# A change to a kernel

A Trainium2 kernel in raw Bass. Each change is traced through the code before it is run; then its result is given, and at the end why.

## The inputs

From the reference program:

~~~python
kernel_name = 'mk_decoder_postln_d2_seqx_r4_7a1782'
~~~

The reference program's inputs, by name, type and shape:

~~~text
x: float32 [32, 100, 256]
ctx_1024: float32 [32, 361, 256]
L0_attn_Wq: float32 [256, 512]
L0_attn_bq: float32 [512]
L0_attn_Wk: float32 [256, 512]
L0_attn_bk: float32 [512]
L0_attn_Wv: float32 [256, 512]
L0_attn_bv: float32 [512]
L0_attn_Wo: float32 [512, 256]
L0_attn_bo: float32 [256]
L0_xattn_Wq_c: float32 [256, 256]
L0_xattn_bq_c: float32 [256]
L0_xattn_Wk_s: float32 [256, 256]
L0_xattn_bk_s: float32 [256]
L0_xattn_Wv_s: float32 [256, 256]
L0_xattn_bv_s: float32 [256]
L0_xattn_Wq_s: float32 [256, 256]
L0_xattn_bq_s: float32 [256]
L0_xattn_Wk_c: float32 [256, 256]
L0_xattn_bk_c: float32 [256]
L0_xattn_Wv_c: float32 [256, 256]
L0_xattn_bv_c: float32 [256]
L0_xattn_Wg: float32 [256, 512]
L0_xattn_bg: float32 [256]
L0_ffn_gate_w: float32 [256, 64]
L0_ffn_gate_b: float32 [64]
L0_ffn_w1: float32 [64, 256, 1024]
L0_ffn_b1: float32 [64, 1024]
L0_ffn_w2: float32 [64, 1024, 256]
L0_ffn_b2: float32 [64, 256]
L1_attn_W_kqv: float32 [256, 768]
L1_attn_m: float32 [16, 1, 1]
L1_xattn_Wq: float32 [256, 256]
L1_xattn_bq: float32 [256]
L1_xattn_Wk: float32 [256, 256]
L1_xattn_bk: float32 [256]
L1_xattn_Wv: float32 [256, 256]
L1_xattn_bv: float32 [256]
L1_xattn_Wo: float32 [256, 256]
L1_xattn_bo: float32 [256]
L1_xattn_rel_k_table: float32 [65, 16]
L1_xattn_rel_v_table: float32 [65, 16]
L1_ffn_w_gate: float32 [768, 256]
L1_ffn_w_up: float32 [768, 256]
L1_ffn_w_down: float32 [256, 768]
~~~

## The kernel

This version passes the check below. Parts that the changes do not touch are left out, as marked.

~~~python
from contextlib import ExitStack
import concourse.bass as bass
from concourse import mybir
F32 = mybir.dt.float32
U32 = mybir.dt.uint32
ALU = mybir.AluOpType
ACT = mybir.ActivationFunctionType
AX = mybir.AxisListType
P = 128
LN_EPS = 1e-5
ROUND = 12582912.0
TINY = 1e-12
# ... lines 13 to 20 left out
    def sb(self, name, shape, dt=F32):
        return self.ctx.enter_context(self.nc.sbuf_tensor(f"{self.stage}_{name}", shape, dt))
    def ps(self, name, shape, dt=F32):
        return self.ctx.enter_context(self.nc.psum_tensor(f"{self.stage}_{name}", shape, dt))
    def sem(self, name):
        self.sems.append(self.nc.alloc_semaphore(name=f"{self.stage}_{name}"))
        return self.sems[-1]
class Chain:
    def __init__(self, eng, sem, per):
        self.eng, self.sem, self.per, self.n, self.turn = eng, sem, per, 0, 0
    def start(self, turn):
        self.turn, self.n = turn, 0
# ... lines 33 to 38 left out
def at(x, i):
    v = x[:, bass.ds(i, 1)]
    return v.rearrange("p a b -> p (a b)") if len(v.shape) == 3 else v.rearrange("p a b c -> p (a b) c")
class Turn:
    def __init__(self, i, parity, half):
        self.i, self.parity, self.half = i, parity, half
# ... lines 45 to 47 left out
    def within(self, n):
        return not isinstance(self.i, int) or 0 <= self.i < n
def turns(eng, body, first, loop_from, loop_to, last):
    for i in range(first, loop_from):
        body(Turn(i, i % 2, i // 2))
    with eng.Fori(0, (loop_to - loop_from) // 2) as j:
        for k in range(2):
            i = loop_from + k
            body(Turn(2 * j + i, i % 2, j + i // 2))
    for i in range(loop_to, last):
        body(Turn(i, i % 2, i // 2))
class Round:
# ... lines 60 to 64 left out
    def half(self, n):
        return self.round * (self.period // n) + self.phase // n
    def within(self, n):
        return not isinstance(self.i, int) or 0 <= self.i < n
# ... lines 69 to 79 left out
    S, B, _ = stats.shape
# ... lines 81 to 109 left out
def linear_attention(nc, io, keep):
    B, S, D = io["x"].shape
    E = io["L0_attn_Wq"].shape[1]
    KC, EC = D // P, E // P
    G = 4
    TURNS = B // G
    N = G * S
    y_nat = keep["y"]
    with ExitStack() as ctx:
# ... lines 119 to 130 left out
        xT = m.sb("xT", [P, 2, KC, N])
# ... lines 132 to 137 left out
        den = m.sb("den", [S, G])
# ... lines 139 to 339 left out
def mutual_attention(nc, io, keep):
    B, S, D = io["x"].shape
    L = io["ctx_1024"].shape[1]
    KC = D // P
# ... lines 344 to 346 left out
    SCALE = float(D) ** -0.5
    y_nat, mean, rstd = keep["y"], keep["mean"], keep["rstd"]
    with ExitStack() as ctx:
# ... lines 350 to 366 left out
        ctx_T = m.sb("ctx_T", [P, 2, KC, L])
        xn = m.sb("xn", [S, 2, D])
        xT = m.sb("xT", [P, KC, S])
# ... lines 370 to 417 left out
        s_ctx = [m.sem(f"context{v}_loaded") for v in range(2)]
        s_xn = m.sem("rows_normalised")
# ... lines 420 to 536 left out
        def _(dve):
# ... lines 538 to 553 left out
            def turn(t):
                prev, b, nxt = t + -1, t, t + 1
                if nxt.within(B):
                    for n, out in enumerate((xn[:, nxt.parity, :], at(y_nat, nxt.i))):
                        last = nc.vector.tensor_scalar(out, at(y_nat, nxt.i), mean[:, bass.ds(nxt.i, 1)],
                                                       rstd[:, bass.ds(nxt.i, 1)], ALU.subtract, ALU.mult)
                        last.then_inc((s_xn, s_xn_kept)[n], 1)
# ... lines 561 to 565 left out
                if nxt.within(B):
# ... lines 567 to 574 left out
                    nc.vector.tensor_scalar(nmx1[:], mx1[:], -SCALE, None, ALU.mult).then_inc(s_mx1, 1)
# ... lines 576 to 578 left out
                    nc.vector.tensor_scalar(nmx2[:], mx2[:], -SCALE, None, ALU.mult).then_inc(s_mx2, 1)
# ... lines 580 to 596 left out
                if prev.within(B):
                    dve.wait_ge(s_out, prev.i + 2)
                    dve.wait_ge(s_xn_kept, prev.i + 1)
                    nc.vector.tensor_tensor(at(y_nat, prev.i), ps_out, at(y_nat, prev.i), ALU.add).then_inc(s_sum, 1)
                    dve.wait_ge(s_sum, prev.i + 1)
                    nc.vector.bn_stats(at(keep["stats"], prev.i), at(y_nat, prev.i)).then_inc(s_stats, 1)
            turns(dve, turn, -1, 1, B - 1, B + 1)
        @block.tensor
        def _(pe):
            def mm(out, lhsT, rhs, k, n, start=None, stop=None):
                return nc.tensor.matmul(out, lhsT, rhs, start=(k == 0) if start is None else start,
                                        stop=(k == n - 1) if stop is None else stop)
# ... lines 609 to 626 left out
            pe.sem_inc(s_y, 2)
            pe.sem_inc(s_s2, 2)
            pe.sem_inc(s_p1T, 1)
            pe.sem_inc(s_t, 1)
            pe.sem_inc(s_out, 1)
            def turn(t):
                prev, b, nxt = t + -1, t, t + 1
                v, vn = b.parity, nxt.parity
                if nxt.within(B):
                    pe.wait_ge(s_xn, nxt.i + 1)
# ... lines 637 to 670 left out
                if nxt.within(B):
# ... lines 672 to 675 left out
                    pe.wait_ge(s_ctx[vn], 32 * nxt.half + 32)
# ... lines 677 to 679 left out
                    mm(ps_s1[0:S, 0:L], rows[:], sel_c[:], 1, 2).then_inc(s_s1, 1)
# ... lines 681 to 706 left out
def routed_ffn(nc, io, keep):
    B, S, D = io["x"].shape
    E, _, H = io["L0_ffn_w1"].shape
    KC, HC = D // P, H // P
    TOP, CAP = 3, P
    G = 4
    GROUPS = B // G
    FAR = 1 << 17
    y_nat, mean, rstd = keep["y"], keep["mean"], keep["rstd"]
    x_rows = nc.dram_tensor("moe_x_rows", (B * S + CAP, D), F32, kind="Internal").ap()
    y_rows = [nc.dram_tensor(f"moe_y_rows{v}", (B * S + CAP, D), F32, kind="Internal").ap() for v in range(2)]
    DEEP = 4
    table = nc.dram_tensor("moe_table", (CAP * E, 2), U32, kind="Internal").ap()
    with ExitStack() as ctx:
        m = Names(nc, ctx, "moe")
        ident = m.sb("ident", [P, P])
        before = m.sb("before", [S, S])
# ... lines 724 to 759 left out
        w2 = m.sb("w2", [P, DEEP, HC, D])
# ... lines 761 to 772 left out
        sem = m.sem
# ... lines 774 to 793 left out
        s_stats, s_took = sem("stats_ready"), sem("waits_taken")
        block = ctx.enter_context(nc.Block())
        @block.sync
        def _(sp):
# ... lines 798 to 805 left out
            sp.dma_start(y_rows[1][0:B * S].rearrange("(r p) d -> p r d", p=P),
                         zeros[:].unsqueeze(1).to_broadcast([P, B * S // P, D])).then_inc(s_spare, 16)
# ... lines 808 to 818 left out
            for e in range(DEEP):
                sp.dma_start(w1[:, e], io["L0_ffn_w1"][e].rearrange("(c p) h -> p c h", p=P)).then_inc(s_w1[e], 16)
                sp.dma_start(w2[:, e], io["L0_ffn_w2"][e].rearrange("(c p) d -> p c d", p=P)).then_inc(s_w2[e], 16)
                sp.dma_start(b2[:, e], io["L0_ffn_b2"][e].partition_broadcast(P)).then_inc(s_b2[e], 16)
            def keep_rows(g):
                sp.wait_ge(s_xg, g.i + 1)
                sp.sem_inc(s_took, 1)
# ... lines 826 to 841 left out
        def _(pool):
# ... lines 843 to 859 left out
            def route(g):
                v = g.parity
                pool.wait_ge(s_slots, g.i + 1)
                pool.sem_inc(s_took, 1)
# ... lines 864 to 874 left out
            def gather(t):
                v = t.parity
                pool.wait_ge(s_xeT, t.i + 1)
                pool.sem_inc(s_took, 1)
                nc.gpsimd.tensor_copy(place[:, v:v + 1], at(places, t.i)[:, 0:1]).then_inc(s_col, 1)
                pool.wait_ge(s_col, t.i + 1)
                pool.sem_inc(s_took, 1)
# ... lines 882 to 884 left out
            def add(t):
                v = t.parity
                if not isinstance(t.i, int) or t.i > 1:
                    pool.wait_ge(s_added[v], 16 * t.half)
                    pool.sem_inc(s_took, 1)
                nc.gpsimd.tensor_copy(place_out[:, v:v + 1], at(places, t.i)[:, 0:1]).then_inc(s_col_out, 1)
                pool.wait_ge(s_ye_sb, t.i + 3)
                pool.sem_inc(s_took, 1)
                pool.wait_ge(s_col_out, t.i + 1)
                pool.sem_inc(s_took, 1)
# ... lines 895 to 928 left out
        def _(pe):
            def mm(out, lhsT, rhs, k, n):
                return nc.tensor.matmul(out, lhsT, rhs, start=(k == 0), stop=(k == n - 1))
            pe.wait_ge(s_w, 16 * 3)
            pe.wait_ge(s_const, 10)
            pe.sem_inc(s_h, 4)
            pe.sem_inc(s_ye, 2)
            pe.sem_inc(s_xeT, 2)
# ... lines 937 to 965 left out
            def rowsT(e):
                v = e.phase % 2
                pe.wait_ge(s_xe[v], 16 * e.half(2) + 16)
# ... lines 969 to 998 left out
        def _(dve):
# ... lines 1000 to 1002 left out
            dve.sem_inc(s_ye_sb, 2)
            dve.sem_inc(s_yb, 2)
            dve.sem_inc(s_hot_pos, 1)
            dve.sem_inc(s_earlier, 1)
            def route(t):
                g, nxt, far = t, t + 1, t + 2
                if far.within(GROUPS):
                    if not isinstance(far.i, int) or far.i > 1:
                        dve.wait_ge(s_xg_out[far.parity], 32 * far.half)
# ... lines 1012 to 1016 left out
                if nxt.within(GROUPS):
# ... lines 1018 to 1022 left out
                    dve.sem_inc(s_took, 1)
# ... lines 1024 to 1027 left out
                    dve.sem_inc(s_took, 1)
# ... lines 1029 to 1045 left out
                if g.within(GROUPS):
# ... lines 1047 to 1056 left out
                    nc.vector.tensor_tensor(logit[:], top_v[:, v, :, 0:TOP],
                                            top_v[:, v, :, 0:1].to_broadcast([S, G, TOP]), ALU.subtract).then_inc(s_logit, 1)
# ... lines 1059 to 1065 left out
                    if not isinstance(g.i, int) or g.i > 1:
                        dve.wait_ge(s_scat[v], g.half * (16 * G * TOP))
                    nc.vector.tensor_copy(slot_u[:, v], slot[:])
                    nc.vector.tensor_copy(entry[:, v, :, :, 0], row_f[:].unsqueeze(2).to_broadcast([S, G, TOP]))
                    nc.vector.tensor_tensor(entry[:, v, :, :, 1].bitcast(F32), expd[:],
                                            recs[:].unsqueeze(2).to_broadcast([S, G, TOP]), ALU.mult).then_inc(s_slots, 1)
# ... lines 1072 to 1080 left out
            def expert(t):
# ... lines 1082 to 1089 left out
                if not isinstance(t.i, int) or t.i > 1:
                    dve.wait_ge(s_added[v], 16 * t.half(2))
# ... lines 1092 to 1096 left out
            for g in range(GROUPS):
# ... lines 1098 to 1101 left out
                for b in range(g * G, (g + 1) * G):
                    nc.vector.bn_stats(keep["stats"][:, b, :], y_nat[:, b, :]).then_inc(s_stats, 1)
# ... lines 1104 to 1114 left out
def causal_heads(nc, io, keep):
    B, S, D = io["x"].shape
    NH = io["L1_attn_m"].shape[0]
    HD = D // NH
    KC = D // P
    HC = NH // KC
# ... lines 1121 to 1123 left out
    HALF = NH // 2
    RING = 4
    SCALE = float(D) ** -0.5
    LOW = -1e30
    y_nat, mean, rstd = keep["y"], keep["mean"], keep["rstd"]
    with ExitStack() as ctx:
# ... lines 1130 to 1136 left out
        parity = m.sb("parity", [P, 2])
        ident = m.sb("ident", [P, P])
        xn = m.sb("xn", [S, RING, D])
        xT = m.sb("xT", [P, KC, S])
        qT = m.sb("qT", [P, KC, S])
# ... lines 1142 to 1163 left out
        sem = m.sem
        s_w, s_const, s_head, s_ones = sem("weights"), sem("constants"), sem("head_masks"), sem("values_preset")
        s_rel, s_bias, s_par = sem("distances"), sem("bias_table"), sem("parity_masks")
        s_xn, s_xT, s_xT_sb = sem("rows_normalised"), sem("xT_transposed"), sem("xT_stored")
        s_k, s_q, s_q_sb, s_k_sb = sem("k_projected"), sem("q_projected"), sem("q_stored"), sem("k_spread")
        s_v, s_v_sb = sem("values"), sem("values_stored")
        s_s, s_sc, s_mx = sem("scores"), sem("scores_biased"), sem("maxima")
# ... lines 1171 to 1183 left out
        def _(pool):
# ... lines 1185 to 1201 left out
            def turn(t):
                for h in range(2):
                    half = slice(h * HALF, (h + 1) * HALF)
# ... lines 1205 to 1210 left out
        def _(act):
            act.sem_inc(s_p, 2)
# ... lines 1213 to 1218 left out
            def weights(b, h):
                half = slice(h * HALF, (h + 1) * HALF)
                act.wait_ge(s_low, 2 * b.i + (h + 1))
                act.wait_ge(s_t, 2 * b.i + (h + 1))
                nc.scalar.activation(prob[:, half], low[:, half], ACT.Exp).then_inc(s_p, 1)
            def turn(t):
# ... lines 1225 to 1231 left out
                if far.within(B):
                    act.wait_ge(s_xT, far.i + 1)
                    nc.scalar.copy(xT[:], ps_xT).then_inc(s_xT_sb, 1)
# ... lines 1235 to 1243 left out
                if far.within(B):
                    act.wait_ge(s_q, far.i + 1)
                    nc.scalar.copy(qT[:], ps_q).then_inc(s_q_sb, 1)
# ... lines 1247 to 1253 left out
        def _(dve):
            dve.wait_ge(s_head, 3)
            nc.vector.reduce_sum(parity[:], in_head[:].rearrange("p (j e) -> p e j", e=2), AX.X).then_inc(s_par, 1)
            dve.sem_inc(s_att, 1)
            def biased(b, h):
                half = slice(h * HALF, (h + 1) * HALF)
                dve.wait_ge(s_s, b.i + 1)
# ... lines 1261 to 1267 left out
                nc.vector.reduce_max(mx[:, half], sc[:, half], AX.X).then_inc(s_mx, 1)
            def turn(t):
# ... lines 1270 to 1282 left out
                if prev.within(B):
                    dve.wait_ge(s_att, prev.i + 2)
                    nc.vector.tensor_tensor(at(y_nat, prev.i), att[:].rearrange("p h d -> p (h d)"),
                                            xn[:, prev.phase, :], ALU.add).then_inc(s_sum, 1)
                if far.within(B):
                    if not isinstance(far.i, int) or far.i >= RING:
                        dve.wait_ge(s_sum, far.i - (RING - 1))
                    nc.vector.tensor_scalar(xn[:, far.phase, :], at(y_nat, far.i), mean[:, bass.ds(far.i, 1)],
                                            rstd[:, bass.ds(far.i, 1)], ALU.subtract, ALU.mult).then_inc(s_xn, 1)
                if prev.within(B):
                    dve.wait_ge(s_sum, prev.i + 1)
                    nc.vector.bn_stats(at(keep["stats"], prev.i), at(y_nat, prev.i)).then_inc(s_stats, 1)
# ... lines 1295 to 1299 left out
        def _(pe):
            def mm(out, lhsT, rhs, k, n):
                return nc.tensor.matmul(out, lhsT, rhs, start=(k == 0), stop=(k == n - 1))
            pe.wait_ge(s_w, 32)
            pe.wait_ge(s_const, 3)
            pe.sem_inc(s_t, 2)
            def scores(b):
# ... lines 1307 to 1317 left out
                last.then_inc(s_s, 1)
# ... lines 1319 to 1350 left out
            def turn(t):
                prev, b, nxt, far = t + -1, t, t + 1, t + 2
                if nxt.within(B):
                    scores(nxt)
                    for k in range(KC):
                        last = mm(ps_v, xT[:, k, :], w[:, k, 2 * D:3 * D], k, KC)
                    last.then_inc(s_v, 1)
                if far.within(B):
                    pe.wait_ge(s_xn, far.i + 1)
                    for c in range(KC):
                        last = nc.tensor.transpose(ps_xT[:, c, :], xn[:, far.phase, c * P:(c + 1) * P], ident[0:S, 0:S])
# ... lines 1362 to 1379 left out
def relative_cross(nc, io, keep):
    B, S, D = io["x"].shape
    L = io["ctx_1024"].shape[1]
    N_REL, HD = io["L1_xattn_rel_k_table"].shape
    REACH = N_REL // 2
    ND = 2 * REACH
    NH = D // HD
    KC = D // P
    HC = NH // KC
# ... lines 1389 to 1391 left out
    NEAR = S + REACH - 1
    LEFT = S - 1 - REACH
    RW = NEAR + S - 1
    PW = REACH + NEAR
    FAR = LEFT + 1
    PAIRS = NH // 2
    QUAD = P // (2 * HD)
    GROUPS = NH // QUAD
    TILE = 2 * HD
    SCALE = float(HD) ** -0.5
    y_nat, mean, rstd = keep["y"], keep["mean"], keep["rstd"]
    r_rows = nc.dram_tensor("rel_scores", (2, S, NH, RW), F32, kind="Internal").ap()
    p_rows = nc.dram_tensor("rel_weights", (2, S, NH, PW), F32, kind="Internal").ap()
    with ExitStack() as ctx:
# ... lines 1406 to 1409 left out
        bo = m.sb("bo", [S, D])
        last_v = m.sb("last_v", [R, 1, HD])
        tabT = m.sb("tabT", [P, N_REL])
        tab_diff = m.sb("tab_diff", [P, ND])
        tabT_heads = m.sb("tabT_heads", [P, HC, ND])
# ... lines 1415 to 1419 left out
        in_head = m.sb("in_head", [P, HC])
        parity = m.sb("parity", [P, 2])
# ... lines 1422 to 1424 left out
        pick = m.sb("pick", [P, 2, P])
        swap = m.sb("swap", [P, 2, P])
        zeros = m.sb("zeros", [S, NH, RW - NEAR])
# ... lines 1428 to 1434 stand in the diff
        r_ext = m.sb("r_ext", [S, NH, NEAR])
        r_key = m.sb("r_key", [S, 2, NH, NEAR])
        nmx = m.sb("nmx", [S, NH])
# ... lines 1438 to 1440 left out
        by_dist = m.sb("by_dist", [S, NH, ND])
        distT = m.sb("distT", [P, PAIRS, S])
# ... lines 1443 to 1451 left out
        sem = m.sem
        s_w, s_const, s_head, s_zero = sem("weights"), sem("constants"), sem("head_masks"), sem("zeros_in_dram")
        s_tab, s_ready = sem("table_steps"), sem("tables_ready")
        s_ctx = [sem(f"context{v}_loaded") for v in range(2)]
        s_xn = sem("rows_normalised")
        s_job, s_job_sb = sem("banks_filled"), [sem(f"bank{v}_emptied") for v in range(2)]
        s_xb = sem("residual_ready")
        s_qh = sem("queries_spread")
        s_rpad = sem("distances_padded")
        s_rout, s_rkey = sem("distances_in_dram"), sem("distances_by_key")
        s_s, s_add, s_neg, s_p = sem("scores"), sem("scores_added"), sem("maxima_negated"), sem("weights_ready")
        s_t, s_t_sb, s_pv, s_att = sem("weights_transposed"), sem("weightsT_stored"), sem("values_summed"), sem("sums_kept")
        s_pout, s_pdist, s_far, s_far_sum = (sem("weights_in_dram"), sem("weights_by_distance"), sem("far_masked"),
                                             sem("far_summed"))
        s_stats, s_took = sem("stats_ready"), sem("waits_taken")
# ... lines 1467 to 1474 stand in the diff
        def bank(what):
# ... lines 1476 to 1492 stand in the diff
            n = NUMBER[what]
            eng.wait_ge(s_job_sb[n % 2], before(t, n, n % 2) + 1)
        def job(t, place):
            n = PLACES[place]
# ... lines 1497 to 1503 stand in the diff
        def group_before(t, g):
            return (t, g - 2) if g >= 2 else (t + -1, GROUPS + g - 2)
        @block.sync
        def _(sp):
            for n, tile in w.items():
                sp.dma_start(tile[:], io["L1_xattn_" + n].rearrange("(c p) d -> p c d", p=P)).then_inc(s_w, 16)
            for n, tile in cols.items():
                sp.dma_start(tile[:], io[f"L1_xattn_{n}_cols"]).then_inc(s_w, 16)
            sp.dma_start(bv[:], io["L1_xattn_bv"].partition_broadcast(R)).then_inc(s_w, 16)
            sp.dma_start(bo[:], io["L1_xattn_bo"].partition_broadcast(S)).then_inc(s_w, 16)
            sp.dma_start(last_v[:, 0, :], io["L1_xattn_rel_v_table"][N_REL - 1].partition_broadcast(R)).then_inc(s_w, 16)
            sp.dma_start(tab_v_last[:], io["L1_xattn_rel_v_table"][N_REL - 1].partition_broadcast(P)).then_inc(s_w, 16)
            for h in range(HC):
                sp.dma_start(tabT[h * HD:(h + 1) * HD, :], io["L1_xattn_rel_k_tableT"]).then_inc(s_w, 16)
            for h in range(2):
                sp.dma_start(tab_v[h * ND:(h + 1) * ND, :], io["L1_xattn_rel_v_table"][0:ND]).then_inc(s_w, 16)
            sp.wait_ge(s_const, 4)
            for v in range(2):
                sp.dma_start(r_rows[v, :, :, NEAR:RW], zeros[:]).then_inc(s_zero, 16)
                sp.dma_start(p_rows[v, :, :, 0:REACH], zeros[:, :, 0:REACH]).then_inc(s_zero, 16)
            sp.wait_ge(s_zero, 64)
            def store(b, g):
                sp.wait_ge(s_p, GROUPS * b.i + (g + 2))
# ... lines 1527 to 1542 stand in the diff
                        wait_filled(sp, t + -1, "d1")
                    sp.dma_start(by_dist[:], bass.AP(p_rows.tensor, p_rows[v].offset,
# ... lines 1545 to 1566 stand in the diff
            nc.gpsimd.memset(ident[:], 1.0).then_inc(s_const, 1)
            nc.gpsimd.memset(beyond[:], 1.0).then_inc(s_const, 1)
            nc.gpsimd.memset(zeros[:], 0.0).then_inc(s_const, 1)
            nc.gpsimd.memset(vals[:], 1.0).then_inc(s_const, 1)
# ... lines 1571 to 1575 left out
                                        fill=0.0, base=HD - 2 * HD * e, channel_multiplier=-1).then_inc(s_const, 1)
            nc.gpsimd.affine_select(out=ident[:], in_=ident[:], pattern=[[1, P]], compare_op=ALU.is_equal,
                                    fill=0.0, base=0, channel_multiplier=-1).then_inc(s_const, 1)
            nc.gpsimd.affine_select(out=beyond[:], in_=beyond[:], pattern=[[-1, FAR]], compare_op=ALU.is_ge,
# ... lines 1580 to 1586 stand in the diff
                        pool.wait_ge(s_far_sum, prev.i)
# ... lines 1588 to 1605 stand in the diff
            act.wait_ge(s_ready, 1)
            act.sem_inc(s_p, 1)
            def empty(t, place):
# ... lines 1609 to 1612 left out
                if what == "xT":
                    nc.scalar.copy(xT[:], two(what)).then_inc(s_job_sb[n % 2], 1)
                elif what in ("r0", "r1"):
                    h = int(what[1])
                    if h == 0 and (not isinstance(b.i, int) or b.i > 0):
                        act.wait_ge(s_rout, 16 * b.i)
                    nc.scalar.copy(r_ext[:, h * HC:(h + 1) * HC, LEFT:NEAR],
                                   bank(what)[0:S, 0:HC * ND].rearrange("p (h r) -> p h r", h=HC)).then_inc(s_job_sb[n % 2], 1)
                elif what in ("d0", "d1"):
                    h = int(what[1])
                    nc.scalar.copy(distT[:, h * PAIRS // 2:(h + 1) * PAIRS // 2, :], bank(what)[:, 0:PAIRS // 2 * S].rearrange(
                        "p (n s) -> p n s", n=PAIRS // 2)).then_inc(s_job_sb[n % 2], 1)
# ... lines 1625 to 1636 left out
            def weights(t, g, k):
                if not t.within(B):
                    return
                act.wait_ge(s_neg, PAIRS * t.i + (2 * g + k + 1))
# ... lines 1641 to 1649 left out
            def turn(t):
                for g in range(GROUPS):
# ... lines 1652 to 1655 left out
                    empty(t, 4 * g + 1)
                    transposed(pt, pg, 1)
                    weights(t, g, 1)
# ... lines 1659 to 1665 stand in the diff
            tab.start(0)
            dve.wait_ge(s_w, 16 * (4 + 2 + 4 + HC + 2))
            dve.wait_ge(s_head, 3)
            dve.wait_ge(s_const, 10)
            nc.vector.tensor_scalar(k_bias[:], cols["bk"][:], tabT[:, ND:ND + 1], None, ALU.add)
            nc.vector.tensor_scalar(bq_scaled[:], cols["bq"][:], SCALE, None, ALU.mult)
            tab(nc.vector.reduce_sum(parity[:], in_head[:].rearrange("p (j e) -> p e j", e=2), AX.X))
            tab(nc.vector.tensor_scalar(tab_diff[:], tabT[:, 0:ND], tabT[:, ND:ND + 1], None, ALU.subtract))
            tab(nc.vector.tensor_tensor(tabT_heads[:].rearrange("p (e j) r -> p e j r", e=2),
                                        tab_diff[:].unsqueeze(1).unsqueeze(1).to_broadcast([P, 2, QUAD, ND]),
                                        in_head[:].rearrange("p (j e) -> p e j", e=2).unsqueeze(3).to_broadcast([P, 2, QUAD, ND]),
                                        ALU.mult))
            tab(nc.vector.tensor_tensor(v_bias[:], bv[:].rearrange("p (h d) -> p h d", h=NH),
                                        last_v[:, 0:1, :].to_broadcast([R, NH, HD]), ALU.add))
            tab(nc.vector.tensor_tensor(tab_v[:], tab_v[:], tab_v_last[:], ALU.subtract))
            for q in range(QUAD):
                for i in range(2):
                    at_ = TILE * (2 * (q % 2) + i) + HD * (q // 2)
                    nc.vector.tensor_copy(tab_v_wide[i * ND:(i + 1) * ND, q, at_:at_ + HD], tab_v[i * ND:(i + 1) * ND, :])
# ... lines 1685 to 1688 left out
            def empty(t, place):
                n, what, b = job(t, place)
                if what is None or what in ON_ACT:
# ... lines 1692 to 1698 stand in the diff
                    c = int(what[1])
                    if c == 0 and (not isinstance(b.i, int) or b.i > 1):
                        dve.wait_ge(s_pv, GROUPS * (b.i - 1))
                    halves = vals[:, b.parity, c].rearrange("p (k e) (x d) -> p k (e x) d", e=2, x=2)[:, :, 0:4:3, :]
                    nc.vector.tensor_tensor(halves, bank(what)[0:R, 0:D].rearrange("p (k e d) -> p k e d", k=PAIRS, e=2),
                                            v_bias[:].rearrange("p (k e) d -> p k e d", e=2), ALU.add).then_inc(s_job_sb[n % 2], 1)
                elif what == "den":
                    nc.vector.reciprocal(rec[:], two(what)).then_inc(s_job_sb[n % 2], 1)
                elif what == "w2":
                    wait_emptied(dve, t, "den")
                    nc.vector.tensor_tensor(attT[:], two(what), rec[:], ALU.mult).then_inc(s_job_sb[n % 2], 1)
                elif what == "out":
                    dve.wait_ge(s_xb, b.i + 1)
                    nc.vector.tensor_tensor(at(y_nat, b.i), bank(what)[0:S, 0:D], at(y_nat, b.i), ALU.add).then_inc(s_job_sb[n % 2], 1)
                    wait_emptied(dve, t, what)
                    nc.vector.bn_stats(at(keep["stats"], b.i), at(y_nat, b.i)).then_inc(s_stats, 1)
            def maxima(t, g, k):
                if not t.within(B):
                    return
                n = PAIRS * t.i + (2 * g + k)
                if g == 0 and k == 0:
                    dve.wait_ge(s_rkey, 16 * t.i + 16)
                bank = ps_s[0:S, 2 * k:2 * k + 2]
                two = slice(QUAD * g + 2 * k, QUAD * g + 2 * k + 2)
                dve.wait_ge(s_s, n + 1)
                nc.vector.tensor_tensor(bank[:, :, 0:NEAR], bank[:, :, 0:NEAR], r_key[:, t.parity, two, :],
                                        ALU.add).then_inc(s_add, 1)
                dve.wait_ge(s_add, n + 1)
                nc.vector.tensor_reduce(nmx[:, two], bank[:, :, 0:L], AX.X, ALU.max, negate=True).then_inc(s_neg, 1)
            def normalise(b):
                if not b.within(B):
                    return
                if not isinstance(b.i, int) or b.i > 0:
                    dve.wait_ge(s_xb, b.i)
                nc.vector.tensor_scalar(xn[:], at(y_nat, b.i), mean[:, bass.ds(b.i, 1)],
# ... lines 1734 to 1741 stand in the diff
                    if g == 1 and prev.within(B):
                        dve.wait_ge(s_pv, GROUPS * prev.i + GROUPS)
                        nc.vector.tensor_copy(raw[:], ps_raw).then_inc(s_att, 1)
                    for k in range(4):
                        empty(t, 4 * g + k)
                    if g == 1 and prev.within(B):
# ... lines 1748 to 1755 stand in the diff
                return nc.tensor.matmul(out, lhsT, rhs, start=(k == 0), stop=(k == n - 1))
            pe.wait_ge(s_ready, 1)
            def fill(t, place):
# ... lines 1759 to 1765 left out
                if what == "xT":
                    pe.wait_ge(s_xn, b.i + 1)
                    for c in range(KC):
                        last = nc.tensor.transpose(two(what)[:, c, :], xn[:, c * P:(c + 1) * P], ident[0:S, 0:S])
                elif what == "q":
                    wait_emptied(pe, t, "xT")
                    for c in range(KC):
                        for k in range(KC):
                            last = mm(two(what)[:, c, :], w["Wq"][:, k, c * P:(c + 1) * P], xT[:, k, :], k, KC)
# ... lines 1775 to 1781 stand in the diff
                        pe.wait_ge(s_ctx[b.parity], 16 * b.half + 16)
                    for k in range(KC):
                        last = mm(out[:, 0:L], w["Wk"][:, k, c * P:(c + 1) * P], ctx_T[:, b.parity, k, :], k, KC)
                elif what in ("v0", "v1", "v2"):
                    c = int(what[1])
                    for k in range(KC):
                        last = mm(out[0:R, 0:D], ctx_T[:, b.parity, k, c * STEP:c * STEP + R], w["Wv"][:, k, :], k, KC)
                elif what in ("d0", "d1"):
                    h = int(what[1])
                    pe.wait_ge(s_far_sum, b.i + 1)
                    for k in range(PAIRS // 2):
                        p = h * (PAIRS // 2) + k
                        last = nc.tensor.transpose(out[:, k * S:(k + 1) * S], by_dist[:, 2 * p:2 * p + 2, :].rearrange("p h r -> p (h r)"),
                                                   ident[0:S, 0:S])
                elif what == "den":
                    pe.wait_ge(s_att, b.i + 1)
                    for e in range(2):
                        last = mm(two(what), swap[:, e, :], raw[:].rearrange("p (c e) s -> p e c s", e=2)[:, e], e, 2)
                elif what == "w2":
                    for e in range(2):
                        nc.tensor.matmul(two(what), pick[:, e, :], raw[:].rearrange("p (c e) s -> p e c s", e=2)[:, e],
                                         start=(e == 0), stop=False)
                    wait_emptied(pe, t, "d1")
                    for q in range(QUAD):
                        last = nc.tensor.matmul(two(what), tab_v_wide[:, q, :],
                                                distT[:].rearrange("p (c q) s -> p q c s", c=KC)[:, q],
                                                start=False, stop=(q == QUAD - 1))
                else:
                    wait_emptied(pe, t, "w2")
                    for k in range(KC):
                        last = mm(out[0:S, 0:D], attT[:, k, :], w["Wo"][:, k, :], k, KC)
                last.then_inc(s_job, 1)
            def scores(t, g):
# ... lines 1815 to 1817 left out
                if g == 0:
                    pe.wait_ge(s_qh, t.i + 1)
                    wait_emptied(pe, t + -1, "k1")
                for j in range(QUAD):
                    rows = slice(j * TILE, (j + 1) * TILE)
                    last = mm(ps_s[0:S, j, 0:L], q_par[rows, t.parity, g % 2, g // 2, :], kT[rows, t.parity, g // 2, :], 0, 1)
                    if j % 2:
                        last.then_inc(s_s, 1)
# ... lines 1826 to 1837 left out
            def sums(pt, pg):
                if not pt.within(B):
                    return
                if pg == 0:
                    wait_emptied(pe, pt + -1, "v2")
# ... lines 1843 to 1845 left out
                for c in range(CH):
                    r = R if c == CH - 1 else STEP
                    for j in range(QUAD):
                        last = mm(ps_raw[j * TILE:(j + 1) * TILE, pg, :], vals[0:r, pt.parity, c, head_of(pg, j), :],
                                  probT[0:r, pg % 2, c, j, :], c, CH)
                last.then_inc(s_pv, 1)
            def turn(t):
                for g in range(GROUPS):
# ... lines 1854 to 1857 left out
                    weightsT(pt, pg, 0)
                    fill(t, 4 * g + 1)
                    weightsT(pt, pg, 1)
# ... lines 1861 to 1867 stand in the diff
    top = m.sb(f"{tag}_top", [parts, 1])
    all_top = m.sb(f"{tag}_all_top", [parts, 1])
    s_top, s_all, s_scale, s_inv = (m.sem(f"{tag}_{n}") for n in ("top", "all_top", "scaled", "inverted"))
# ... lines 1871 to 1883 left out
def quantised_ffn(nc, io, keep):
    B, S, D = io["x"].shape
    I = io["L1_ffn_w_up"].shape[0]
    BLOCK = 32
    KC, IC = D // P, I // P
    G = 4
    GROUPS = B // G
    N = G * S
    y_nat, mean, rstd = keep["y"], keep["mean"], keep["rstd"]
    up_rows = nc.dram_tensor("ffn_up", (GROUPS, P, IC, N), F32, kind="Internal").ap()
    with ExitStack() as outer:
# ... lines 1895 to 1903 left out
        with ExitStack() as ctx:
# ... lines 1905 to 1973 left out
            def _(act):
                act.wait_ge(s_shift, 1)
                with act.Fori(0, GROUPS) as g:
                    for q in range(G):
                        b = g * G + q
                        nc.scalar.activation(at(y_nat, b), at(y_nat, b), ACT.Identity, bias=shift[:, bass.ds(b, 1)],
                                             scale=rstd[:, bass.ds(b, 1)]).then_inc(s_x, 1)
# ... lines 1981 to 1984 left out
        with ExitStack() as ctx:
# ... lines 1986 to 1997 left out
            NH = 2 * IC
# ... lines 1999 to 2023 left out
            def _(act):
# ... lines 2025 to 2028 left out
                def turn(t):
                    if not t.within(GROUPS):
                        storeT(t + 1)
                    if t.within(GROUPS):
                        for n in range(NH):
# ... lines 2034 to 2037 left out
                            if n == 0 and (not isinstance(t.i, int) or t.i > 1):
                                act.wait_ge(s_up[t.parity], 16 * t.half)
# ... lines 2040 to 2043 left out
            def _(sp):
                def turn(t):
                    sp.wait_ge(s_h_sb, NH * t.i + IC)
                    sp.dma_start(up_rows[bass.ds(t.i, 1)].rearrange("g p c n -> p (g c) n"), up[:, t.parity]).then_inc(s_up[t.parity], 16)
# ... lines 2048 to 2079 left out
        with ExitStack() as ctx:
# ... lines 2081 to 2087 left out
            s_r, s_q, s_s, s_sr, s_sq = (m.sem(n) for n in (
# ... lines 2089 to 2094 left out
            def _(act):
                act.wait_ge(s_const, 3)
                def turn(t):
                    nxt, v = t + 1, t.parity
                    if t.within(GROUPS):
# ... lines 2100 to 2102 left out
                        nc.scalar.activation(sig[:, v], gate_q[:, v], ACT.Sigmoid).then_inc(s_s, 1)
# ... lines 2104 to 2106 left out
                    if t.within(GROUPS):
                        act.wait_ge(s_s, t.i + 1)
# ... lines 2109 to 2134 left out
        with ExitStack() as ctx:
# ... lines 2136 to 2145 left out
            def _(sp):
                def turn(t):
                    if not isinstance(t.i, int) or t.i > 1:
                        sp.wait_ge(s_o, t.i - 1)
                    sp.dma_start(up[:, t.parity], up_rows[bass.ds(t.i, 1)].rearrange("g p c n -> p (g c) n")).then_inc(s_up[t.parity], 16)
                turns(sp, turn, 0, 2, GROUPS, GROUPS)
            @block.scalar
            def _(act):
                act.wait_ge(s_const, 2)
                def turn(t):
                    v = t.parity
                    act.wait_ge(s_up[v], 16 * t.half + 16)
# ... lines 2158 to 2183 left out
        with ExitStack() as ctx:
# ... lines 2185 to 2202 left out
            def _(dve):
# ... lines 2204 to 2210 left out
                def turn(t):
                    if (t + 1).within(GROUPS):
                        quantise(t + 1)
                    if t.within(GROUPS):
                        for q in range(G):
                            b = t.i * G + q
                            dve.wait_ge(s_y, b + 1)
                            nc.vector.tensor_tensor(at(y_nat, b), at(y_nat, b), ps_y[0:S, q, 0:D], ALU.subtract).then_inc(s_sum, 1)
                            dve.wait_ge(s_sum, b + 1)
                            nc.vector.bn_stats(at(keep["stats"], b), at(y_nat, b)).then_inc(s_stats, 1)
# ... lines 2221 to 2235 left out
    B, S, D = io["x"].shape
# ... lines 2237 to 2252 left out
def store(nc, keep, out):
    S, B, D = keep["y"].shape
    with ExitStack() as ctx:
        m = Names(nc, ctx, "out")
        s_norm, s_out = m.sem("rows_normalised"), m.sem("stored")
        block = ctx.enter_context(nc.Block())
        part = 8
        @block.vector
        def _(dve):
            with dve.Fori(0, B) as b:
                nc.vector.tensor_scalar(at(keep["y"], b), at(keep["y"], b), keep["mean"][:, bass.ds(b, 1)],
                                        keep["rstd"][:, bass.ds(b, 1)], ALU.subtract, ALU.mult).then_inc(s_norm, 1)
        @block.sync
        def _(sp):
            for b in range(0, B, part):
                sp.wait_ge(s_norm, b + part)
                sp.dma_start(out[b:b + part].rearrange("b s d -> s b d"), keep["y"][:, b:b + part, :]).then_inc(s_out, 16)
            sp.wait_ge(s_out, 16 * (B // part))
# ... lines 2271 to 2308 left out
    arrays, io = {}, {}
# ... lines 2310 to 2312 left out
        io[n] = nc.dram_tensor(f"in_{n}", v.shape, _mybir.dt.from_np(v.dtype), kind="ExternalInput").ap()
# ... lines 2314 to 2317 left out
~~~

## The check

Each version is built for the chip and then run in the instruction-level simulator with its race detector on. The run must end, and the outputs must be finite and agree with the reference within bounds. A version can fail by a data race, a semaphore race, a deadlock, NaN or inf, wrong values, a read of memory that it has not written, or a refusal by the build. The simulator fills memory that was never written with NaN and refuses most reads of bytes that still belong to an earlier tile.

## Change 1, to the kernel above

~~~diff
--- before.py
+++ after.py
@@ -1428,7 +1428,7 @@
         ctx_T = m.sb("ctx_T", [P, 2, KC, L])
         xn = m.sb("xn", [S, D])
         xT = m.sb("xT", [P, KC, S])
-        qT = m.sb("qT", [P, KC, S])
+        qT = m.sb("qT", [P, 2, KC, S])
         q_par = m.sb("q_par", [P, 2, 2, KC, S])
         kT = m.sb("kT", [P, 2, KC, L])
         vals = m.sb("vals", [R, 2, CH, NH, TILE])
@@ -1467,8 +1467,9 @@
         block = ctx.enter_context(nc.Block())
         def head_of(g, j):
             return (g // 2) * HC + 2 * j + g % 2
-        JOBS = [("next", "xT"), ("next", "k0"), ("next", "q"), ("next", "k1"), ("next", "r0"), ("next", "v0"),
-                ("next", "r1"), ("next", "v1"), ("last", "den"), ("last", "d0"), ("last", "d1"), ("last", "w2"),
+        AHEAD = {"after": 2, "next": 1, "last": -1}
+        JOBS = [("after", "xT"), ("next", "k0"), ("after", "q"), ("next", "k1"), ("after", "r0"), ("next", "v0"),
+                ("after", "r1"), ("next", "v1"), ("last", "den"), ("last", "d0"), ("last", "d1"), ("last", "w2"),
                 ("next", "v2"), ("last", "out")]
         PLACES = [0, 1, 2, 3, 4, 5, 6, None, 7, 8, 9, 10, 11, 12, None, 13]
         NUMBER = {what: n for n, (_, what) in enumerate(JOBS)}
@@ -1476,17 +1477,15 @@
             return ps_m[:, NUMBER[what] % 2]
         def two(what):
             return bank(what)[:, 0:KC * S].rearrange("p (c s) -> p c s", c=KC)
-        def share(n, v, *kinds):
-            return sum(who in kinds and v in (None, k % 2) for k, (who, _) in enumerate(JOBS[:n]))
+        def share(n, v, kind):
+            return sum(who == kind and v in (None, k % 2) for k, (who, _) in enumerate(JOBS[:n]))
         def before(t, n, v=None):
-            nj, both = len(JOBS), ("next", "last")
-            nexts = share(nj, v, "next")
-            if isinstance(t.i, int) and t.i <= 0:
-                return (t.i + 1) * nexts + share(n, v, "next")
-            if isinstance(t.i, int) and t.i >= B - 1:
-                return (2 * nexts + (B - 2) * share(nj, v, *both) + (t.i - (B - 1)) * share(nj, v, "last")
-                        + share(n, v, "last"))
-            return 2 * nexts + (t.i - 1) * share(nj, v, *both) + share(n, v, *both)
+            nj = len(JOBS)
+            if isinstance(t.i, int):
+                return sum(share(nj, v, kind) * min(max(t.i + ahead, 0), B) + ((t + ahead).within(B) and share(n, v, kind))
+                           for kind, ahead in AHEAD.items())
+            return (t.i * sum(share(nj, v, kind) for kind in AHEAD)
+                    + sum(share(nj, v, kind) * ahead + share(n, v, kind) for kind, ahead in AHEAD.items()))
         def wait_filled(eng, t, what):
             eng.wait_ge(s_job, before(t, NUMBER[what]) + 1)
         def wait_emptied(eng, t, what):
@@ -1497,7 +1496,7 @@
             if n is None:
                 return None, None, None
             who, what = JOBS[n]
-            b = t + 1 if who == "next" else t + -1
+            b = t + AHEAD[who]
             return (n, what, b) if b.within(B) else (None, None, None)
         def group(t, g):
             return (t, g - 1) if g >= 1 else (t + -1, GROUPS - 1)
@@ -1527,16 +1526,24 @@
                 sp.dma_start(p_rows[b.parity, :, QUAD * g:QUAD * (g + 1), REACH:PW],
                              prob[:, b.parity, QUAD * g:QUAD * (g + 1), 0:NEAR]).then_inc(s_pout, 16)
             def turn(t):
-                b, nxt, prev = t, t + 1, t + -1
+                b, nxt, prev, after = t, t + 1, t + -1, t + 2
+                if prev.within(B):
+                    store(prev, GROUPS - 1)
+                if after.within(B):
+                    if not isinstance(after.i, int) or after.i > 1:
+                        wait_filled(sp, t + -1, "v2")
+                    sp.sem_inc(s_took, 1)
+                    sp.dma_start(ctx_T[:, after.parity], io["ctxT"].rearrange("b (c p) l -> p b c l", p=P)[
+                        :, bass.ds(after.i, 1)].rearrange("p b c l -> p (b c) l")).then_inc(s_ctx[after.parity], 16)
                 if nxt.within(B):
+                    sp.wait_ge(s_rout, 16 * nxt.i + 16)
+                    sp.sem_inc(s_took, 1)
                     if not isinstance(nxt.i, int) or nxt.i > 1:
-                        wait_filled(sp, t + -2, "v2")
-                    sp.sem_inc(s_took, 1)
-                    sp.dma_start(ctx_T[:, nxt.parity], io["ctxT"].rearrange("b (c p) l -> p b c l", p=P)[
-                        :, bass.ds(nxt.i, 1)].rearrange("p b c l -> p (b c) l")).then_inc(s_ctx[nxt.parity], 16)
+                        sp.wait_ge(s_add, PAIRS * (nxt.i - 1))
+                    sp.dma_start(r_key[:, nxt.parity], bass.AP(r_rows.tensor, r_rows[nxt.parity].offset + (S - 1),
+                                                   [[NH * RW - 1, S], [RW, NH], [1, NEAR]])).then_inc(s_rkey, 16)
                 if prev.within(B):
                     v = prev.parity
-                    store(prev, GROUPS - 1)
                     sp.wait_ge(s_pout, 16 * GROUPS * prev.i + 16 * GROUPS)
                     sp.sem_inc(s_took, 1)
                     if not isinstance(prev.i, int) or prev.i > 0:
@@ -1545,22 +1552,16 @@
                                                      [[NH * PW + 1, S], [PW, NH], [1, ND]])).then_inc(s_pdist, 16)
                 if b.within(B):
                     store(b, 0)
-                if nxt.within(B):
-                    v = nxt.parity
-                    sp.wait_ge(s_rpad, nxt.i + 1)
-                    sp.dma_start(r_rows[v, :, :, 0:NEAR], r_ext[:]).then_inc(s_rout, 16)
+                if after.within(B):
+                    if not isinstance(after.i, int) or after.i > 1:
+                        sp.wait_ge(s_rkey, 16 * after.i - 16)
+                        sp.sem_inc(s_took, 1)
+                    sp.wait_ge(s_rpad, after.i + 1)
+                    sp.dma_start(r_rows[after.parity, :, :, 0:NEAR], r_ext[:]).then_inc(s_rout, 16)
                 if b.within(B):
                     store(b, 1)
-                if nxt.within(B):
-                    sp.wait_ge(s_rout, 16 * nxt.i + 16)
-                    sp.sem_inc(s_took, 1)
-                    if not isinstance(nxt.i, int) or nxt.i > 1:
-                        sp.wait_ge(s_add, PAIRS * (nxt.i - 1))
-                    sp.dma_start(r_key[:, nxt.parity], bass.AP(r_rows.tensor, r_rows[nxt.parity].offset + (S - 1),
-                                                   [[NH * RW - 1, S], [RW, NH], [1, NEAR]])).then_inc(s_rkey, 16)
-                if b.within(B):
                     store(b, 2)
-            turns(sp, turn, -1, 3, B - 1, B + 1)
+            turns(sp, turn, -2, 3, B - 3, B + 1)
         @block.gpsimd
         def _(pool):
             head_masks(nc, pool, in_head, s_head)
@@ -1580,7 +1581,7 @@
                                     fill=0.0, base=-REACH, channel_multiplier=1).then_inc(s_const, 1)
             pool.wait_ge(s_ready, 1)
             def turn(t):
-                nxt, prev = t + 1, t + -1
+                nxt, prev, after = t + 1, t + -1, t + 2
                 if prev.within(B):
                     pool.wait_ge(s_p, GROUPS * prev.i + (GROUPS + 1))
                     if not isinstance(prev.i, int) or prev.i > 0:
@@ -1588,18 +1589,21 @@
                     nc.gpsimd.tensor_tensor(far[:], prob[:, prev.parity, :, 0:FAR],
                                             beyond[:].unsqueeze(1).to_broadcast([S, NH, FAR]), ALU.mult).then_inc(s_far, 1)
                 if nxt.within(B):
-                    wait_emptied(pool, t, "q")
+                    wait_emptied(pool, t + -1, "q")
+                    if not isinstance(nxt.i, int) or nxt.i > 1:
+                        pool.wait_ge(s_s, PAIRS * (nxt.i - 1))
                     nc.gpsimd.tensor_tensor(q_par[:, nxt.parity].rearrange("p e c s -> p e (c s)"),
-                                            qT[:].rearrange("p c s -> p (c s)").unsqueeze(1).to_broadcast([P, 2, KC * S]),
+                                            qT[:, nxt.parity].rearrange("p c s -> p (c s)").unsqueeze(1).to_broadcast([P, 2, KC * S]),
                                             parity[:].unsqueeze(2).to_broadcast([P, 2, KC * S]), ALU.mult).then_inc(s_qh, 1)
+                if after.within(B):
                     wait_emptied(pool, t, "r1")
                     pool.sem_inc(s_took, 1)
                     nc.gpsimd.tensor_copy(r_ext[:, :, 0:LEFT], r_ext[:, :, LEFT:LEFT + 1].to_broadcast([S, NH, LEFT])
                                           ).then_inc(s_rpad, 1)
-                    pool.wait_ge(s_xn, nxt.i + 1)
+                    pool.wait_ge(s_xn, after.i + 1)
                     pool.sem_inc(s_took, 1)
-                    nc.gpsimd.tensor_tensor(at(y_nat, nxt.i), xn[:], bo[:], ALU.add).then_inc(s_xb, 1)
-            turns(pool, turn, -1, 3, B - 1, B + 1)
+                    nc.gpsimd.tensor_tensor(at(y_nat, after.i), xn[:], bo[:], ALU.add).then_inc(s_xb, 1)
+            turns(pool, turn, -2, 3, B - 3, B + 1)
         ON_ACT = ("xT", "r0", "r1", "k0", "k1", "d0", "d1")
         @block.scalar
         def _(act):
@@ -1659,7 +1663,7 @@
                     empty(t, 4 * g + 2)
                     transposed(pt, pg, 2)
                     empty(t, 4 * g + 3)
-            turns(act, turn, -1, 3, B - 1, B + 1)
+            turns(act, turn, -2, 3, B - 3, B + 1)
         @block.vector
         def _(dve):
             tab = Chain(dve, s_tab, 5)
@@ -1692,7 +1696,9 @@
                     return
                 wait_filled(dve, t, what)
                 if what == "q":
-                    nc.vector.scalar_tensor_tensor(out=qT[:], in0=two(what), scalar=SCALE,
+                    if not isinstance(b.i, int) or b.i > 1:
+                        dve.wait_ge(s_qh, b.i - 1)
+                    nc.vector.scalar_tensor_tensor(out=qT[:, b.parity], in0=two(what), scalar=SCALE,
                                                    in1=bq_scaled[:].unsqueeze(2).to_broadcast([P, KC, S]),
                                                    op0=ALU.mult, op1=ALU.add).then_inc(s_job_sb[n % 2], 1)
                 elif what in ("v0", "v1", "v2"):
@@ -1734,8 +1740,8 @@
                                         rstd[:, bass.ds(b.i, 1)], ALU.subtract, ALU.mult).then_inc(s_xn, 1)
             def turn(t):
                 prev = t + -1
-                if isinstance(t.i, int) and t.i < 0:
-                    normalise(t + 1)
+                if isinstance(t.i, int) and t.i == -2:
+                    normalise(t + 2)
                 for g in range(GROUPS):
                     maxima(t, g, 0)
                     maxima(t, g, 1)
@@ -1748,8 +1754,8 @@
                         dve.wait_ge(s_far, prev.i + 1)
                         dve.wait_ge(s_pdist, 16 * prev.i + 16)
                         nc.vector.reduce_sum(by_dist[:, :, 0], far[:], AX.X).then_inc(s_far_sum, 1)
-                normalise(t + 2)
-            turns(dve, turn, -1, 3, B - 3, B + 1)
+                normalise(t + 3)
+            turns(dve, turn, -2, 3, B - 3, B + 1)
         @block.tensor
         def _(pe):
             def mm(out, lhsT, rhs, k, n):
@@ -1775,7 +1781,7 @@
                 elif what in ("r0", "r1"):
                     if what == "r0":
                         wait_emptied(pe, t, "q")
-                    last = mm(out[0:S, 0:HC * ND], qT[:, int(what[1]), :], tabT_heads[:].rearrange("p h r -> p (h r)"), 0, 1)
+                    last = mm(out[0:S, 0:HC * ND], qT[:, b.parity, int(what[1]), :], tabT_heads[:].rearrange("p h r -> p (h r)"), 0, 1)
                 elif what in ("k0", "k1"):
                     c = int(what[1])
                     if c == 0:
@@ -1861,7 +1867,7 @@
                     fill(t, 4 * g + 2)
                     weightsT(pt, pg, 2)
                     fill(t, 4 * g + 3)
-            turns(pe, turn, -1, 3, B - 1, B + 1)
+            turns(pe, turn, -2, 3, B - 3, B + 1)
         finish_norm(nc, m, block, keep, s_stats)
 QMAX = 2.0 ** 15 - 1.0
 def global_scale(nc, m, block, maxima, n_sem, sem_done, parts, scale, inverse, tag):
~~~

### Trace

1. The diff, hunk by hunk.
- `qT` grows to `[P, 2, KC, S]`, one slot per parity.
- `JOBS` moves `xT`, `q`, `r0`, `r1` from "next" to "after", two turns ahead. `AHEAD` names the offsets.
- `share`/`before` are rewritten; they feed every `s_job` and `s_job_sb` wait.
- `job` takes its block from `AHEAD`.
- SP `turn`: `store(prev, GROUPS - 1)` comes first, `ctx_T` loads for `after`, the `r_key` load moves to near the front, and the `r_rows` store is for `after` with a new `s_rkey` wait. Turns start at -2.
- Pool: `q_par` for `nxt`, with a new `s_s` wait; `r_ext` padding and `y_nat` for `after`.
- ACT and PE: new turn ranges; `r0`/`r1` read `qT[:, b.parity]`.
- DVE: `q` writes a `qT` slot after an `s_qh` wait; `normalise` runs one turn earlier.

2. Constants. `PLACES` has 16 entries taken as `4 * g + k`, so `GROUPS` is 4. `maxima` uses pairs 0 and 1 within `QUAD`, so `QUAD` is 4, `NH` 16 and `PAIRS` 8. `scores` increments `s_s` twice per group, which is 8 per block and agrees.

3. Does `before` still count the jobs? A kind that is `a` turns ahead has run t+a times before turn t, clamped to 0..B. The integer branch uses `min(max(t.i + ahead, 0), B)` and adds the partial share only inside range. At t=-2 only "after" jobs run (four of them), and `before(-2, 2)` is 1 for `q`, with only `xT` ahead of it. The loop form has no clamp, but it covers t=3..B-4, and the t-1 queries keep t-1-1 at 1 or more. Both forms agree, and the trip count (B-6)//2 is whole for even B. This count is sound.

4. Is a `qT` slot overwritten too early? At turn t, DVE writes block t+2. The last users of that slot are `q_par` and `r0`/`r1` of block t. `dve.wait_ge(s_qh, b.i - 1)` with b=t+2 asks for t+1 increments, so block t's `q_par` is finished. The filled count for `q` on `s_job` lies beyond the earlier `r1`, whose matmul is therefore complete. Each reader waits for the emptying of `q`: Pool at turn t-1 for block t+1, PE in the same turn. Closed.

5. Is `q_par` overwritten while PE scores read it? For nxt=t+1 the slot held block t-1, and `pool.wait_ge(s_s, PAIRS * (nxt.i - 1))` asks for 8t, all scores through t-1. The new line closes it.

6. `ctx_T` for `after` reuses block t's slot. `wait_filled(sp, t + -1, "v2")` names the last job that reads block t, and `s_ctx` has one semaphore per parity. At t=0 it is block 0's `v2`, filled in turn -1. Closed.

7. `xn` and `y_nat`: `normalise(t + 3)` waits `s_xb` >= t+3, so Pool has added `bo` for block t+2. That Pool instruction follows its `r1` wait, hence PE's transposes of `xn`. The first trip normalises block 0 at t=-2 and then block 1. Closed.

8. `r_ext` and `r_rows`: ACT `r0` waits `s_rout` >= 16*b.i, so the previous store has read `r_ext`. The store for block t+2 reuses the DRAM slot of block t, whose reader is the `r_key` load of block t. `sp.wait_ge(s_rkey, 16 * after.i - 16)` is 16(t+1), the full count of loads 0..t, if the count identifies those loads. That condition needs a test.

9. How many `r_key` loads can be in flight on the single `s_rkey`? SP by hand:
- t=-1: waits `s_rout` >= 16 and issues `r_key` for block 0. Next comes the `r_rows` store of block 1, which waits only `s_rpad` >= 2, since `after.i > 1` is false.
- t=0: `prev` is out of range. The `ctx_T` load waits for `v2` of turn -1. The `r_key` branch waits `s_rout` >= 32; `nxt.i > 1` is false, so there is no `s_add` wait. It issues `r_key` for block 1.

Does one of those waits cover load 0's count on `s_rkey`? `s_rpad` follows `r1`, and `v2` needs `ctx_T` and `Wv`. `s_rout` is fed by stores to `r_rows`. None depends on `s_rkey`. The consumer of load 0, `maxima(0, 0, 0)` on DVE, comes in turn 0, and SP waits on nothing from it before issuing load 1.

10. Does a middle trip repair this? At turn t, before the load of t+1, SP waits `s_p` for block t-1, `v2` of turn t-1, `s_rout` 16(t+1)+16, and `s_add` >= 8t. The last means the maxima of t-1, which prove loads through t-1. The turn t-1 wait on `s_rkey` was 16t, again loads through t-1. Load t's own count on `s_rkey` is not covered, so the increments of loads t and t+1 are unordered throughout.

In the earlier order the load stood after `store(b, 1)`. That waits on `s_p` for block t group 1, which follows block t's maxima and so `s_rkey` >= 16t+16. The move took that ordering away.

11. Is this harmless because both loads are on SP's queue? The Trainium skill's page on DMA says completion is not FIFO per issuing engine, and that each participating engine posts its own +1. It warns that with two DMAs in flight sharing one semaphore, a wait for the first can pass on the second's early increments. DVE's `dve.wait_ge(s_rkey, 16 * t.i + 16)` at t=0 wants 16 while two loads can supply up to 32. As far as ordering on `s_rkey` goes, it can be met by a mix. SP's `s_rkey` >= 16 at t=0, before overwriting `r_rows[0]`, has the same defect. Some other streams that overlap, such as `s_ctx` and `s_job_sb`, have one semaphore per slot; `s_rkey` has one in all.

12. Remaining places. `s_rout`: store t+2 is issued after the wait for store t+1, so one is in flight. `s_pout` is waited as a full total before `store(b, 0)`. For deadlock: `store(b, 0)` needs `r_key` of b, issued a turn earlier; `s_rpad` for t+2 needs only `r1` of turn t. No cycle appears. `qT` growth is small.

13. Weighing. Job counts, slots and deadlock waits hold. The fault met first is at turn 0, where the wait on `s_rkey` can be met by increments of either of two unordered loads. It stands on every schedule as missing ordering, even if load 0 lands in time. The forecast is a semaphore race on `s_rkey`.

Verdict before the run: it fails with a semaphore race (chance of passing: 14 in 100).

### Result

The version failed with a semaphore race.

~~~text
SemaphoreRace: SP (I-5316) increments semaphore 116:rel_distances_by_key from 16 to 32 and is not ordered after DVE (I-6496)'s wait for it >= 16, which can be met by SP (I-5308) (incremented it to 16) and also by this update: on hardware the wait may pass after either.
~~~

## Trying a fix

Steps 9 to 11 found this: the DVE wait for `s_rkey` at least 16 counts load 0 (I-5308), while load 1 (I-5316) raises 16 to 32 without ordering after either. Moving SP's later `s_rkey` wait ahead of the load supplies that order.

~~~diff
--- before.py
+++ after.py
@@ -1537,4 +1537,7 @@
                         :, bass.ds(after.i, 1)].rearrange("p b c l -> p (b c) l")).then_inc(s_ctx[after.parity], 16)
                 if nxt.within(B):
+                    if not isinstance(nxt.i, int) or nxt.i > 0:
+                        sp.wait_ge(s_rkey, 16 * nxt.i)
+                        sp.sem_inc(s_took, 1)
                     sp.wait_ge(s_rout, 16 * nxt.i + 16)
                     sp.sem_inc(s_took, 1)
@@ -1554,7 +1557,4 @@
                     store(b, 0)
                 if after.within(B):
-                    if not isinstance(after.i, int) or after.i > 1:
-                        sp.wait_ge(s_rkey, 16 * after.i - 16)
-                        sp.sem_inc(s_took, 1)
                     sp.wait_ge(s_rpad, after.i + 1)
                     sp.dma_start(r_rows[after.parity, :, :, 0:NEAR], r_ext[:]).then_inc(s_rout, 16)
~~~

Before load t+1, SP now waits for 16(t+1), the full count of loads 0..t. Each uncounted increment therefore follows those that DVE counted. The same wait precedes the `r_rows` store for t+2, so that reuse stays guarded. Load t was issued a turn earlier and needs nothing from this one, so no deadlock cycle appears. No memory or semaphore is added. The main risk is a second fault hidden by the first, perhaps in left-out lines. Chance of passing: 85 in 100.

The patched version passed the check.

The run confirms that the moved wait removes the race in the simulator; the patched version was not run on a chip. It cures the fault, since load t+1 now follows loads 0..t. It holds the `by_dist` load behind the same wait. The two hunks were tested only together, and no other printed place needs the same mend.

## Why change 1 failed

An increment that a `wait_ge` did not count is safe when ordered after the wait or after the increments that it counted. This rule comes from the checker's ordering of semaphores. Before the change `store(b, 1)` gave the first order. By the Trainium skill's page on DMA, mixed +1s of two DMAs in flight on one semaphore can fill a count early; nothing was run on a chip here.

The trace in hindsight. The forecast of the trace was right. Steps 9 to 11 decided it.

Step 8's condition on `s_rkey` at 16(t+1) was rightly left open and then found unsafe. The numbers recount: at t=0 SP waits `s_rout` for 32, then issues load 1; a middle trip's `s_add` is 8t.

Step 2 took `QUAD` and `GROUPS` from the places and slices printed; step 3 used an even B, which the input shapes give as 32. The patched version differs from the failing one only in where SP waits for `s_rkey`, so its pass supports, in the simulator, steps 3 to 7 and step 12's view that no cycle appears.

To carry over. When a DMA load is issued earlier in a turn, check whether a wait that it still follows proves the previous load's count on the same semaphore; if not, and some wait counts the previous load without the new one, the increments of both loads can feed that wait.
